# A change to a kernel

A Trainium2 kernel in raw Bass. Each change is traced through the code before it is run; then its result is given, and at the end why.

## The inputs

The reference program's inputs, by name, type and shape:

~~~text
x: float32 [4, 512, 256]
ctx_1024: float32 [4, 512, 256]
L0_xattn_Wq: float32 [256, 256]
L0_xattn_bq: float32 [256]
L0_xattn_Wk: float32 [256, 256]
L0_xattn_bk: float32 [256]
L0_xattn_Wv: float32 [256, 256]
L0_xattn_bv: float32 [256]
L0_xattn_Wo: float32 [256, 256]
L0_xattn_bo: float32 [256]
L0_ffn_norm_w: float32 [256]
L0_ffn_wq: float32 [256, 2048]
L0_ffn_keys: float32 [8, 64, 2, 128]
L0_ffn_expert_down: float32 [4096, 256]
L0_ffn_expert_up: float32 [4096, 256]
~~~

## The kernel

This version passes the check below. Parts that the changes do not touch are left out, as marked.

~~~python
import numpy as np
import concourse.bass as bass
from concourse import mybir
from contextlib import ExitStack
F32 = mybir.dt.float32
BF16 = mybir.dt.bfloat16
I32 = mybir.dt.int32
U32 = mybir.dt.uint32
ALU = mybir.AluOpType
ACT = mybir.ActivationFunctionType
AX = mybir.AxisListType
B, S, D = 4, 512, 256
NT = B * S
P = 128
KD = D // P
H, DK = 16, 16
HG = 4
NG = B * H // HG
TB = S // P
NSLOT = 6
QPART = (0, 0, 1, 1, 0, 2)
KPART = (0, 1, 0, 1, 2, 0)
SK = NSLOT * DK
MR = 2
EPS = 1e-5
FH, NK, TOPK = 8, 64, 16
NE = NK * NK
HP = FH * 2
JL = NE // P
TILES = NT // P
CH = 2
TC = CH * P
TK = 16
BPT = P // TK
PAIR = 2
OJB = 4
TP = TK // PAIR
ROWS = [TOPK // (a + 1) for a in range(TOPK)]
NC = sum(ROWS)
SEGS = []
# ... lines 41 to 45 left out
GONE = float(np.float32(-3.0e38))
PBITS, LOW = 25, 7
TWO_ONES = float(np.uint32(0x3F803F80).view(np.float32))
class Arena:
    def __init__(self, tensor, words):
        self.tensor, self.words, self.at = tensor, words, 0
    def take(self, words, dt=F32):
        a = self.at
        self.at += (words + 7) // 8 * 8
        assert self.at <= self.words, self.at
        v = self.tensor[:, a:a + words]
        return v if dt == F32 else v.bitcast(dt)
def build(nc, x, ctx_in, Wq, bq, Wk, bk, Wv, bv, Wo, bo, norm_w, wq, keys, down, up, out):
    ctx = ExitStack()
    with ctx:
        def sem(name):
            return ctx.enter_context(nc.semaphore(name))
        parts_d = nc.dram_tensor("parts_d", (B, 2, 3, D, S), BF16, kind="Internal").ap()
        mrow_d = nc.dram_tensor("mrow_d", (NG, MR * HG, S), BF16, kind="Internal").ap()
        x1_d = nc.dram_tensor("x1_d", (NT, D), F32, kind="Internal").ap()
        xn_d = nc.dram_tensor("xn_d", (P, KD, NT + P), F32, kind="Internal").ap()
        downT_d = nc.dram_tensor("downT_d", (P, KD, JL, P), F32, kind="Internal").ap()
        tok_d = nc.dram_tensor("tok_d", (TILES * P, 5 * P), BF16, kind="Internal").ap()
        WORDS = 53200
        mem = Arena(ctx.enter_context(nc.sbuf_tensor("mem", [P, WORDS], F32)), WORDS)
        psum = [ctx.enter_context(nc.psum_tensor(f"bank{i}", [P, 512], F32)) for i in range(8)]
# ... lines 72 to 158 left out
        SLOTS = NG + 2
        NA = 4
        LAST = NA - 1
        TASKS = ([("search", h) for h in range(FH)] +  [("choose", s) for s in range(4)] +
                 [("keys", 0)] + [("extract", s) for s in range(4)])
        def spread(n_tiles, first, steps):
            n = n_tiles * len(TASKS)
            return [(first + t * (steps - first) // n, t // len(TASKS), *TASKS[t % len(TASKS)]) for t in range(n)]
        BEGIN = (8 * 16 + 2, 10 * 16 + 10, 13 * 16 + 5, NG * 16 + 2)
        FIRST_HALF, OTHER_HALF, PARTS = (8, 11, 14, 16), (9, 11, 14, 17), (10, 13, 15)
# ... lines 169 to 175 left out
        before = [(0, "xT", (0, 0)), (0, "xT", (0, 1)), (0, "cT", (0, 0)), (0, "cT", (0, 1)), (0, "proj", (0, 0)),
                  (0, "proj", (0, 1)), (0, "proj", (0, 2)), (0, "proj", (0, 3)), (0, "v", (0, 0)), (0, "v", (0, 1))]
# ... lines 178 to 206 left out
        END = [(0, "oT", NG - 1), (0, "aT", (B - 1, 0)), (0, "aT", (B - 1, 1)), (0, "o", (B - 1, 0)), (0, "o", (B - 1, 1)),
               (4, "yT", (B - 1, 0)), (5, "yT", (B - 1, 1)), (6, "tok", LAST)]
        SIM_AT = (2, 4)
# ... lines 210 to 212 left out
        def place(name, index):
            e = order[(name, index)]
            return e % 2, e // 2, psum[6 + e % 2]
        def wait_taken(eng, name, index):
            bank, n, _ = place(name, index)
            eng.wait_ge(misc_read[bank], n + 1)
        def wait_filled(eng, name, index):
            bank, n, ps = place(name, index)
            eng.wait_ge(misc_full[bank], n + 1)
            return ps, misc_read[bank]
# ... lines 223 to 256 left out
        HBN = 8
# ... lines 258 to 295 left out
        def pool_splits(b, n):
            return n // 2 if b == 0 else 4 * b + n - 2
        def parts_ready(eng, b, n):
            if b == 0 and n % 2:
                eng.wait_ge(split_own, 4 * (n // 2 + 1))
            else:
                eng.wait_ge(split, 4 * (pool_splits(b, n) + 1))
        def sim_filled(eng, tile):
            if isinstance(tile, int) and tile < NA:
                if tile >= 0:
                    wait_filled(eng, "sim", (tile, 1))
            else:
                eng.wait_ge(sim_mm, tile * 2 - (2 * NA - 2))
        def sim_taken(eng, tile, n):
            if isinstance(tile, int) and tile < NA:
                wait_taken(eng, "sim", (tile, n))
            else:
                eng.wait_ge(sim_ev, tile * 2 - (2 * NA - 1 - n))
        def tok_filled(eng, tile):
            if isinstance(tile, int) and tile < NA:
                if tile >= 0:
                    wait_filled(eng, "tok", tile)
            else:
                eng.wait_ge(tok_mm, tile - (NA - 1))
        OWN = (0, 1, 2, 3, 6, 10, 14)
        def block_weighed(eng, c):
            if c in OWN:
                eng.wait_ge(ow_own, OWN.index(c) + 1)
            elif c >= 0:
                eng.wait_ge(ow_rdy, c + 1 - sum(o < c for o in OWN))
        def product_made(eng, k, q):
            if q % 2:
                eng.wait_ge(m_pool, k * 8 + (q // 2 + 1))
            else:
                eng.wait_ge(m_rdy, k * 8 + (q // 2 + 1))
        def at_least(eng, s, value):
            if isinstance(value, int) and value <= 0:
                return
            eng.wait_ge(s, value)
        class Steps:
            def __init__(self, eng, s):
                self.eng, self.s, self.n = eng, s, 0
            def count(self, instruction):
                instruction.then_inc(self.s, 1)
                self.n += 1
                return self.n
            def after(self, n):
                self.eng.wait_ge(self.s, n)
            def all(self):
                if self.n:
                    self.after(self.n)
            def restart(self):
                if self.n:
                    self.after(self.n)
                    self.eng.sem_clear(self.s)
                    self.n = 0
        def runs(eng, run):
            run(-1, 3, NA, 4, -1)
            run(2, 4, NA + 4, TILES - NA - 4, 2)
            run(6, 1, TILES, 0, 6)
            run(7, 1, TILES, 0, 7)
            run(8, 1, TILES, 0, 8)
        def on(k, lo, hi):
            return k is None or lo <= k <= hi
        FEW = 3
# ... lines 361 to 384 left out
        def back(k, par, kk, q, lag):
            q -= lag
            if q >= 0:
                return k, par, kk, q
            return k - 1, 1 - par, None if kk is None else kk - 1, q + 16
        def by_block(numbers):
            return numbers[:, 0:P], numbers[:, P:5 * P].rearrange("p (b c t) -> p b c t", b=BPT, c=4)
        def weighing(q, tt):
            own = oj[q // OJB % 2][:, q % OJB * TP:(q % OJB + 1) * TP]
            i0 = own.unsqueeze(1).to_broadcast([P, 3, TP, JL, PAIR])
            w = by_block(tt)[1][:, q % BPT, 1:4, :].rearrange("p w (a t) -> p w a t", a=TP)
            return i0, w.unsqueeze(3).to_broadcast([P, 3, TP, JL, PAIR])
        def stack(g, w, s):
            b, r = g // HG, g % HG
            tile, n, c = (qst, 0, QPART[s]) if w == "q" else (kst, 1, KPART[s])
            rows = parts_d[b, n, c, r * HG * DK:(r + 1) * HG * DK, :]
            return tile[g % 4][s * DK:(s + 1) * DK], rows.rearrange("(h d) t -> d h t", d=DK)
        block = ctx.enter_context(nc.Block())
        @block.sync
        def _(sp):
            def load_weight(n, src, done):
                sp.dma_start(w_sb[n], src.rearrange("(k p) n -> p k n", p=P)).then_inc(done, 16)
            def load_x(b):
                if b >= 3:
                    wait_taken(sp, "o", (b - 3, 1))
                sp.dma_start(x_sb[b % 3], x[b].rearrange("(t p) d -> p t d", p=P)).then_inc(x_ld[b % 3], 16)
                if b >= 2:
                    wait_taken(sp, "cT", (b - 2, 1))
                sp.dma_start(c_sb[b % 2], ctx_in[b].rearrange("(t p) d -> p t d", p=P)).then_inc(c_ld[b % 2], 16)
            def store_parts(b, n):
                parts_ready(sp, b, n)
                dst = parts_d[b, n % 2, :, (n // 2) * P:(n // 2 + 1) * P, :].rearrange("c p t -> p c t")
                sp.dma_start(dst, part[n % 2]).then_inc(part_wr[n], 16)
            def load_stacks(g, which=("q", "k")):
                b, r = g // HG, g % HG
                if g >= 4:
                    sp.wait_ge(pv_done, 4 * (g - 3))
                for w in which:
                    sp.wait_ge(part_wr[2 * (r // 2) + (w == "k")], 16 * (b + 1))
                    for s in range(NSLOT):
                        dst, src = stack(g, w, s)
                        sp.dma_start(dst, src).then_inc(st_ld[g % 4], 16)
            def relay_max(g):
                wait_taken(sp, "max", g)
                sp.dma_start(mrow_d[g], mrow[g % 2][0:MR * HG, :]).then_inc(mr_wr[g % 2], 16)
                sp.wait_ge(mr_wr[g % 2], 16 * (g // 2 + 1))
                sp.dma_start(qst[g % 4][SK:SK + MR], mrow_d[g].rearrange("(c h) t -> c h t", c=MR)).then_inc(mr_ld[g % 4], 16)
            def load_setup(n):
                if n < JL // 2:
                    if n >= 2:
                        wait_taken(sp, "down", n - 2)
                    src = down.rearrange("(p j) d -> p j d", j=JL)
                    sp.dma_start(dn_sb[n % 2], src[:, 2 * n:2 * n + 2, :]).then_inc(dn_ld[n % 2], 16)
                if n < HP // 2:
                    if n >= 2:
                        wait_taken(sp, "kyT", n - 2)
                    sp.dma_start(wq_sb[n % 2], wq.rearrange("(k p) n -> p k n", p=P)[:, :, n * 2 * P:(n + 1) * 2 * P])\
                      .then_inc(wq_ld[n % 2], 16)
                    sp.dma_start(ky_sb[n % 2][0:NK], keys[n]).then_inc(wq_ld[n % 2], 16)
            def store_sum(b, e):
                n = 2 * b + e
                rows = slice(b * S + e * TC, b * S + (e + 1) * TC)
                sp.wait_ge(e_out, 2 * (n + 1))
                sp.dma_start(x1_d[rows, :].rearrange("(t p) d -> p t d", p=P), x1[e]).then_inc(x1_wr[e], 16)
            def store_normed(b, e):
                n = 2 * b + e
                rows = slice(b * S + e * TC, b * S + (e + 1) * TC)
                wait_taken(sp, "yT", (b, e))
                sp.dma_start(xn_d[:, :, rows], xnT[e]).then_inc(xn_wr[e], 16)
                if n == HBN - 1:
                    sp.dma_start(xn_d[:, :, NT:NT + P], xnT[e][:, :, TC - P:TC]).then_inc(xn_wr[e], 16)
            def load_sim_input(tile):
                if not isinstance(tile, int) or tile > 0:
                    sim_filled(sp, tile - 1)
                sp.dma_start(xs, xn_d[:, :, bass.ds(tile * P, P)]).then_inc(xs_ld, 16)
            def store_choice(tile):
                if isinstance(tile, int) and tile < NA:
                    wait_taken(sp, "tok", tile)
                else:
                    sp.wait_ge(tok_ev, tile - (NA - 1))
                sp.dma_start(tok_d[bass.ds(tile * P, P), :], tokS).then_inc(tok_wr, 16)
# ... lines 466 to 516 left out
                    wait_taken(sp, "down", g)
                    sp.dma_start(downT_d[:, :, 2 * g:2 * g + 2, :], dT[g % 2]).then_inc(dT_wr[g % 2], 16)
                for tile in range(1, NA):
                    if g == BEGIN[tile] // 16:
                        store_choice(tile - 1)
            def load_choice(tile, r):
                if isinstance(tile, int):
                    block_weighed(sp, (tile - 3) * BPT - 1)
                    block_weighed(sp, (tile - 3) * BPT - 2)
                    at_least(sp, oh_rdy, (tile - 3) * BPT)
                sp.wait_ge(tok_wr, (tile + 1) * 16)
                sp.dma_start(tokT[r], tok_d[bass.ds(tile * P, P), :]).then_inc(tokT_ld[r], 16)
            JQ = JL // 4
            def load_down(i):
                sp.dma_start(downT[:, :, i * JQ:(i + 1) * JQ, :], downT_d[:, :, i * JQ:(i + 1) * JQ, :]).then_inc(dt_ld[i], 16)
            def load_up(i):
                src = up.rearrange("(p j) d -> p j d", j=JL)[:, i * JQ:(i + 1) * JQ, :]
                sp.dma_start(up_sb[:, i * JQ:(i + 1) * JQ, :], src).then_inc(up_ld[i], 16)
            for d in dT_wr:
                sp.wait_ge(d, 16 * (JL // 4))
            sp.wait_ge(pv_done, 4 * NG)
            load_choice(0, 0)
            load_choice(1, 1)
            load_sim_input(NA)
            load_down(0)
            load_down(1)
            def end(q):
                if q == 4:
                    for e in range(2):
                        store_sum(B - 1, e)
                        store_normed(B - 1, e)
                if q == 5:
                    for d in x1_wr:
                        sp.wait_ge(d, 16 * B)
                    sp.wait_ge(xn_wr[0], 16 * B)
                    sp.wait_ge(xn_wr[1], 16 * (B + 1))
                    load_up(0)
                    load_down(2)
                    load_up(1)
                    load_down(3)
                    load_up(2)
                    load_up(3)
                if q == 6:
                    store_choice(LAST)
            def run(*where):
                for q, k, par, kk, now in walk(*where):
                    if kk == -1:
                        end(q)
                    if q == 0 and on(kk, 1, 8):
                        at_least(sp, out_wr, (k - 1) * 16)
                        sp.dma_start(xr, x1_d[bass.ds((k - 1) * TC, TC), :].rearrange("(t p) d -> p t d", p=P))\
                          .then_inc(xr_ld, 16)
                    if q == 2 and on(kk, -1, 6):
                        at_least(sp, g_mm, k * 16)
                        sp.dma_start(xm[1 - par], xn_d[:, :, bass.ds((k + 1) * TC, TC)]).then_inc(xm_ld[1 - par], 16)
                    for tile in now["turn"]:
                        store_choice(tile)
                    for tile in now["fetch"]:
                        load_sim_input(tile)
                    if q == 6 and on(kk, 1, 8):
                        sp.wait_ge(fin_add, k)
                        dst = out.rearrange("b s d -> (b s) d")[bass.ds((k - 1) * TC, TC), :]
                        sp.dma_start(dst.rearrange("(t p) d -> p t d", p=P), xr).then_inc(out_wr, 16)
                    if q == 6 and on(kk, 0, 6):
                        load_choice(k * 2 + 3, 3 if par == 0 else 1)
                    if q == 15 and on(kk, -1, 5):
                        load_choice(k * 2 + 4, 0 if par == 0 else 2)
            runs(sp, run)
            sp.wait_ge(out_wr, 8 * 16)
        @block.gpsimd
        def _(pool):
            nc.gpsimd.memset(identf, 0.0).then_inc(consts, 1)
            nc.gpsimd.memset(ones, 1.0).then_inc(consts, 1)
            nc.gpsimd.memset(half, -0.5).then_inc(consts, 1)
            nc.gpsimd.memset(place_of[:, 0:1], NK << LOW).then_inc(econst, 1)
            nc.gpsimd.memset(place_of[:, 1:2], 1 << LOW).then_inc(econst, 1)
            nc.gpsimd.memset(one, 1.0).then_inc(econst, 1)
            nc.gpsimd.iota(pcode, pattern=[[0, FH], [1, NC]], base=8, channel_multiplier=0).then_inc(econst, 1)
            pool.wait_ge(consts, 3)
            nc.gpsimd.affine_select(out=identf, in_=identf, compare_op=ALU.not_equal, fill=1.0, base=0,
                                    pattern=[[-1, P]], channel_multiplier=1).then_inc(consts, 1)
            pool.wait_ge(consts, 4)
            nc.gpsimd.tensor_copy(identb, identf).then_inc(consts, 1)
            steps = Steps(pool, pool_step)
            def each_segment(o, first, second):
                heads = o.shape[1]
                for a, rows, n, at in SEGS:
                    i0 = first[:, :, a:a + rows].unsqueeze(3).to_broadcast([P, heads, rows, n])
                    i1 = second[:, :, 0:n].unsqueeze(2).to_broadcast([P, heads, rows, n])
                    to = o[:, :, at:at + rows * n].rearrange("p h (a b) -> p h a b", a=rows)
                    if rows == 1:
                        to, i0, i1 = to[:, :, 0, :], i0[:, :, 0, :], i1[:, :, 0, :]
                    yield to, i0, i1
            HH = FH // 2
            def candidates(u, half):
                heads = slice(half * HH, (half + 1) * HH)
                at_least(pool, st1, u * FH + (half + 1) * HH)
                if half == 0:
                    at_least(pool, key, u)
                for to, i0, i1 in each_segment(cand[:, heads], s16[:, heads, 0, :], s16[:, heads, 1, :]):
                    nc.gpsimd.tensor_tensor(to, i0, i1, ALU.add).then_inc(cnd, 1)
            def expert_numbers(u):
                if isinstance(u, int) and u == 0:
                    pool.wait_ge(pcd, 1)
                    pool.wait_ge(econst, 4)
                at_least(pool, key, u)
                steps.all()
                n0 = steps.count(nc.gpsimd.tensor_tensor(iw, i16, place_of.unsqueeze(1).unsqueeze(3)
                                                         .to_broadcast([P, FH, 2, TOPK]), ALU.mult))
                steps.after(n0)
                for to, i0, i1 in each_segment(cidx, iw[:, :, 0, :], iw[:, :, 1, :]):
                    nc.gpsimd.tensor_tensor(to, i0, i1, ALU.add).then_inc(cix, 1)
            def weight_parts(v):
                w, c = wpos, tok
                pool.wait_ge(dec_w, v + 1)
                tok_filled(pool, v - 1)
                steps.all()
                n = steps.count(nc.gpsimd.tensor_tensor(w, wf, one.to_broadcast([P, P]), ALU.mult))
                steps.after(n)
                n = steps.count(nc.gpsimd.tensor_scalar(w, w, 0.0, None, ALU.max))
                steps.after(n)
                n = steps.count(nc.gpsimd.tensor_copy(c[:, 2, :], w))
                steps.after(n)
                n = steps.count(nc.gpsimd.tensor_tensor(wres, w, c[:, 2, :], ALU.subtract))
                steps.after(n)
                n = steps.count(nc.gpsimd.tensor_copy(c[:, 3, :], wres))
                steps.after(n)
                nc.gpsimd.tensor_tensor(c[:, 4, :], wres, c[:, 3, :], ALU.subtract).then_inc(wsp, 1)
            def first_rstd(b):
                pool.wait_ge(ln_stat, 8 * (b + 1))
                nc.gpsimd.tensor_scalar(rstd[0], mv[:, :, 1], EPS, None, ALU.add).then_inc(ln_rstd, 1)
                pool.wait_ge(ln_rstd, 2 * b + 1)
                nc.gpsimd.tensor_tensor(rstd[1], rstd[0], half, ALU.pow).then_inc(ln_rstd, 1)
            def split_projection(b, n):
                e = pool_splits(b, n)
                f, c = proj[n % 2], part[n % 2]
                wait_taken(pool, "proj", (b, n))
                if b or n >= 2:
                    pool.wait_ge(part_wr[(n + 2) % 4], 16 * (b if n < 2 else b + 1))
                nc.gpsimd.tensor_copy(c[:, 0, :], f).then_inc(split, 1)
                pool.wait_ge(split, 4 * e + 1)
                nc.gpsimd.tensor_tensor(rest, f, c[:, 0, :], ALU.subtract).then_inc(split, 1)
                pool.wait_ge(split, 4 * e + 2)
                nc.gpsimd.tensor_copy(c[:, 1, :], rest).then_inc(split, 1)
                pool.wait_ge(split, 4 * e + 3)
                nc.gpsimd.tensor_tensor(c[:, 2, :], rest, c[:, 1, :], ALU.subtract).then_inc(split, 1)
            def second_scale(n):
                a, r, v1, v2, v3, s2 = chain
                base = 6 * n
                pool.wait_ge(e_stat, 4 * (n + 1))
                if n:
                    pool.wait_ge(e_out, 2 * n)
                nc.gpsimd.tensor_scalar(a, mve[:, :, 1], EPS, None, ALU.add).then_inc(e_scale, 1)
                pool.wait_ge(e_scale, base + 1)
                nc.gpsimd.tensor_tensor(r, a, half[:, 0:CH], ALU.pow).then_inc(e_scale, 1)
                pool.wait_ge(e_scale, base + 2)
                nc.gpsimd.tensor_tensor(v1, mve[:, :, 1], r, ALU.mult).then_inc(e_scale, 1)
                pool.wait_ge(e_scale, base + 3)
                nc.gpsimd.tensor_tensor(v2, v1, r, ALU.mult).then_inc(e_scale, 1)
                pool.wait_ge(e_scale, base + 4)
                nc.gpsimd.tensor_scalar(v3, v2, EPS, None, ALU.add).then_inc(e_scale, 1)
                pool.wait_ge(e_scale, base + 5)
                nc.gpsimd.tensor_tensor(v2, v3, half[:, 0:CH], ALU.pow).then_inc(e_scale, 1)
                pool.wait_ge(e_scale, base + 6)
                nc.gpsimd.tensor_tensor(s2, v2, r, ALU.mult).then_inc(e_fin, 1)
            def shift_x(b, t):
                if b == 0 and t == 0:
                    pool.wait_ge(o_ld, 6 * 16)
                pool.wait_ge(ln_out, 4 * (b + 1))
                nc.gpsimd.tensor_tensor(x_sb[b % 3][:, t, :], x_sb[b % 3][:, t, :], bo_sb, ALU.add).then_inc(x_bo, 1)
            def set_ones(i):
                pool.wait_ge(consts, 5 + i)
                two = kst[i][SK:SK + MR].rearrange("p h t -> p (h t)").bitcast(F32)
                nc.gpsimd.memset(two, TWO_ONES).then_inc(consts, 1)
            for i in range(4):
                set_ones(i)
            pool.wait_ge(consts, 9)
            first_rstd(0)
            pool.wait_ge(ln_out, 4)
            for i in range(2):
                nc.gpsimd.memset(v_sb[i][:, :, :, DK:32], 1.0).then_inc(consts, 1)
            for n in (0, 2):
                split_projection(0, n)
            numbers = p_sb[2].rearrange("p h t -> p (h t)")[:, 0:P * PAIR].bitcast(I32).rearrange("p (c t) -> p c t", c=P)
            nc.gpsimd.iota(numbers, pattern=[[1, P], [0, PAIR]], base=0, channel_multiplier=0).then_inc(iconst, 1)
            pool.wait_ge(iconst, 1)
            nc.gpsimd.tensor_copy(iota, numbers).then_inc(iconst, 1)
            for g in range(SLOTS):
                b, r = g // HG, g % HG
                if r == 0 and b + 1 < B:
                    first_rstd(b + 1)
                if g in PARTS:
                    weight_parts(PARTS.index(g))
                if g in FIRST_HALF:
                    steps.restart()
                    candidates(FIRST_HALF.index(g), 0)
                if r == 1 and b + 1 < B:
                    for n in range(4):
                        split_projection(b + 1, n)
                        shift_x(b, n)
                if g == NG - HG + 1:
                    for t in range(TB):
                        shift_x(B - 1, t)
                if g in OTHER_HALF:
                    candidates(OTHER_HALF.index(g), 1)
                    expert_numbers(OTHER_HALF.index(g))
                if r == 2 and b >= 1:
                    second_scale(2 * (b - 1))
                    second_scale(2 * (b - 1) + 1)
            def end(q):
                if q in (0, 1):
                    second_scale(2 * (B - 1) + q)
                if q == 3:
                    weight_parts(LAST)
            def weigh(c, par, q):
                pool.wait_ge(oj_rdy, c // OJB + 1)
                at_least(pool, c_mm, c - 1)
                i0, i1 = weighing(q, tokT[2 * (1 - par) + q // BPT])
                nc.gpsimd.tensor_tensor(ow[q % 2], i0, i1, ALU.mult).then_inc(ow_rdy, 1)
            def weigh_hidden(k, par, q):
                pool.wait_ge(g_act, k * 16 + (q + 1))
                if q == 1:
                    pool.wait_ge(c_ev, (k + 1) * 16)
                nc.gpsimd.tensor_tensor(gm[q % 4], gm[q % 4], coef[par][:, 2 * q:2 * q + 2, :], ALU.mult)\
                  .then_inc(m_pool, 1)
            def run(*where):
                for q, k, par, kk, now in walk(*where):
                    if on(kk, -1, 6) and (k + 1) * 16 + q not in OWN:
                        weigh((k + 1) * 16 + q, par, q)
                    if kk == -1:
                        end(q)
                    k1, p1, kk1, q1 = back(k, par, kk, q, 1)
                    if on(kk1, 0, 7) and q1 % 2:
                        weigh_hidden(k1, p1, q1)
                    for tile, half in now["sums"]:
                        candidates(tile, half)
                    for tile in now["numbers"]:
                        expert_numbers(tile)
                    for tile, kind, i in now["tasks"]:
                        if (kind, i) == ("extract", 3):
                            weight_parts(tile)
                steps.restart()
            runs(pool, run)
        @block.scalar
        def _(act):
            act.wait_ge(consts, 2)
            nc.scalar.activation(half_exp, ones[:, 0:1], ACT.Exp).then_inc(table, 1)
            def copy_numbers(ps, done):
                lows, rest = by_block(tokS)
                src = ps[:, 0:5 * P // 2].bitcast(BF16)
                nc.scalar.copy(lows, src[:, 0:P])
                nc.scalar.copy(rest, src[:, P:5 * P].rearrange("p (c b t) -> p b c t", c=4, b=BPT)).then_inc(done, 1)
            def take(name, index):
                if name in ("o", "oT"):
                    return
                ps, done = wait_filled(act, name, index)
                if name in ("xT", "cT"):
                    b, e = index
                    dst = xT if name == "xT" else cT
                    src = ps[:, :].rearrange("p (k t) -> p k t", k=KD)
                    nc.scalar.copy(dst[:, :, e * TC:(e + 1) * TC], src).then_inc(done, 1)
                elif name == "proj":
                    b, n = index
                    if b == 0 and n == 0:
                        act.wait_ge(w_ld, 6 * 16)
                    if b or n >= 2:
                        parts_ready(act, *((b, n - 2) if n >= 2 else (b - 1, n + 2)))
                    nc.scalar.activation(proj[n % 2], ps[:, :], ACT.Identity, bias=bqk[:, n % 2, n // 2:n // 2 + 1])\
                      .then_inc(done, 1)
                elif name == "v":
                    b, e = index
                    if b >= 2:
                        act.wait_ge(pv_done, 16 * (b - 1))
                    if b < 2 and e == 0:
                        act.wait_ge(consts, 11)
                    src = ps[:, :].rearrange("p (t h c) -> p t h c", t=CH, h=H)
                    for t in range(CH):
                        i = nc.scalar.copy(v_sb[b % 2][:, e * CH + t, :, 0:DK], src[:, t])
                    i.then_inc(done, 1)
                elif name == "max":
                    if index >= 2:
                        act.wait_ge(mr_wr[index % 2], 16 * (index // 2))
                    nc.scalar.copy(mrow[index % 2][0:MR * HG, :], ps[0:MR * HG, 0:S // 2].bitcast(BF16)).then_inc(done, 1)
                elif name == "aT":
                    b, e = index
                    src = ps[:, :].rearrange("p (k t) -> p k t", k=KD)
                    if b == 0 and e == 0:
                        act.wait_ge(o_ld, 6 * 16)
                    for c in range(KD):
                        i = nc.scalar.activation(aT[:, c, e * TC:(e + 1) * TC], src[:, c, :], ACT.Identity, bias=bvT[:, c:c + 1])
                    i.then_inc(done, 1)
                elif name == "yT":
                    b, e = index
                    if b == 0 and e == 0:
                        act.wait_ge(o_ld, 6 * 16)
                    if b >= 1:
                        act.wait_ge(xn_wr[e], 16 * b)
                    src = ps[:, :].rearrange("p (k t) -> p k t", k=KD)
                    for c in range(KD):
                        i = nc.scalar.activation(xnT[e][:, c, :], src[:, c, :], ACT.Copy, scale=nw[:, c:c + 1])
                    i.then_inc(done, 1)
                elif name == "down":
                    src = ps[:, :].rearrange("p (k j e) -> p k j e", k=KD, j=2)
                    if index >= 2:
                        act.wait_ge(dT_wr[index % 2], 16 * (index // 2))
                    nc.scalar.copy(dT[index % 2], src).then_inc(done, 1)
                elif name == "sim":
                    tile, n = index
                    if tile and n == 0:
                        act.wait_ge(st1, FH * tile)
                    nc.scalar.copy(sim[:, n * 512:(n + 1) * 512], ps[:, :]).then_inc(done, 1)
                elif name == "tok":
                    if index:
                        act.wait_ge(tok_wr, 16 * index)
                    copy_numbers(ps, done)
                elif name == "wqT":
                    if index >= 1:
                        wait_taken(act, "wqk", index - 1)
                    nc.scalar.copy(wqT, ps[:, :].rearrange("p (c k f) -> p c k f", c=2, k=KD)).then_inc(done, 1)
                elif name == "kyT":
                    nc.scalar.copy(kyT, ps[:, 0:2 * NK].rearrange("p (c n) -> p c n", c=2)).then_inc(done, 1)
                elif name == "wqk":
                    src = ps[:, 0:KD * 2 * NK].rearrange("p (k n) -> p k n", k=KD)
                    nc.scalar.copy(wqk[:, :, index * 2 * NK:(index + 1) * 2 * NK], src).then_inc(done, 1)
                else:
                    raise ValueError(name)
            def probabilities(g, i):
                n = 16 * g + i
                quad, hh = 4 * g + i // HG, i % HG
                act.wait_ge(t_full, n + 1)
                if quad >= 3 and hh == 0:
                    act.wait_ge(pv_done, quad - 2)
                if quad == 2 and hh == 0:
                    act.wait_ge(iconst, 2)
                nc.scalar.activation(p_sb[quad % 3][:, hh, :], psum[3 + n % 2][:, :], ACT.Exp, scale=DK ** -0.5)\
                  .then_inc(p_ready, 1)
            def take_average(g):
                act.wait_ge(pv_done, 4 * (g + 1))
                if g >= 2:
                    bank, n, _ = place("oT", g - 2)
                    act.wait_ge(misc_full[bank], n + 1)
                nc.scalar.copy(oT[g % 2], psum[5][:, :]).then_inc(o_ev, 1)
            for _, name, index in before:
                take(name, index)
                if (name, index) == ("proj", (0, 3)):
                    act.wait_ge(part_wr[1], 16)
                    for s in range(NSLOT):
                        dst, src = stack(0, "k", s)
                        nc.scalar.dma_start(dst, src).then_inc(st_ld[0], 16)
            for g in range(SLOTS):
                for i in range(16):
                    if 2 <= g < NG + 2:
                        probabilities(g - 2, i)
                    if i == 2 and g >= 3:
                        take_average(g - 3)
                    for _, name, index in [e for e in plan[g] if e[0] == i]:
                        take(name, index)
            take_average(NG - 1)
            def take_sim(tile, n):
                act.wait_ge(sim_mm, tile * 2 - (2 * NA - 1 - n))
                if n == 0:
                    at_least(act, st1, tile * FH)
                nc.scalar.copy(sim[:, n * 512:(n + 1) * 512], psum[0][:, :]).then_inc(sim_ev, 1)
            def take_tok(tile):
                tok_filled(act, tile)
                act.wait_ge(tok_wr, tile * 16)
                copy_numbers(psum[1], tok_ev)
            def gelu(g, q):
                act.wait_ge(g_mm, g + 1)
                bank = psum[4 + 3 * (q % 2)][:, :]
                if q % 2:
                    at_least(act, o_mm, g - 3)
                    nc.scalar.activation(gm[q % 4], bank.rearrange("p (j t) -> p j t", j=2), ACT.Gelu).then_inc(g_act, 1)
                else:
                    nc.scalar.activation(bank, bank, ACT.Gelu).then_inc(g_act, 1)
            def take_coef(k, par, q):
                act.wait_ge(c_mm, (k + 1) * 16 + (q + 1))
                if q == 0:
                    at_least(act, m_rdy, k * 8)
                    at_least(act, m_pool, k * 8)
                src = psum[2 + q % 2][:, :].rearrange("p (t j) -> p j t", j=JL)
                nc.scalar.copy(coef[1 - par][:, :, q * TK:(q + 1) * TK], src).then_inc(c_ev, 1)
            def take_out(k):
                act.wait_ge(o_mm, k * 16)
                nc.scalar.copy(outT, psum[6][:, :].rearrange("p (k t) -> p k t", k=KD)).then_inc(ot_ev, 1)
            def end(q):
                for _, name, index in [e for e in END if e[0] == q]:
                    take(name, index)
                if q - 1 in SIM_AT:
                    take_sim(NA, SIM_AT.index(q - 1))
            def run(*where):
                for q, k, par, kk, now in walk(*where):
                    if on(kk, 0, 7):
                        gelu(k * 16 + q, q)
                    k1, p1, kk1, q1 = back(k, par, kk, q, 1)
                    if on(kk1, -1, 6):
                        take_coef(k1, p1, q1)
                    if kk == -1:
                        end(q)
                    if q == 2 and on(kk, 1, 8):
                        take_out(k)
                    for tile in now["turn"]:
                        take_tok(tile)
                    for tile, n in now["mult"]:
# ... lines 921 to 923 left out
        def _(dve):
            def first_norm(b):
                xb = x_sb[b % 3]
                dve.wait_ge(x_ld[b % 3], 16 * (b // 3 + 1))
                for t in range(TB):
                    nc.vector.bn_stats(st6[:, t, :], xb[:, t, :]).then_inc(ln_stat, 1)
                if b:
                    dve.wait_ge(ln_rstd, 2 * b)
                for t in range(TB):
                    dve.wait_ge(ln_stat, 8 * b + t + 1)
                    nc.vector.bn_aggr(mv[:, t, :], st6[:, t, :]).then_inc(ln_stat, 1)
            def first_norm_apply(b):
                dve.wait_ge(ln_rstd, 2 * (b + 1))
                dve.wait_ge(ln_stat, 8 * (b + 1))
                if b:
                    wait_filled(dve, "xT", (b - 1, 1))
                for t in range(TB):
                    nc.vector.tensor_scalar(xn_sb[:, t, :], x_sb[b % 3][:, t, :], mv[:, t, 0:1], rstd[1][:, t:t + 1],
                                            ALU.subtract, ALU.mult).then_inc(ln_out, 1)
            def max_parts(g):
                m, n = mpart[g % 2], nmx[g % 2]
                dve.wait_ge(s_max, 16 * (g + 1))
                if g >= 2:
                    wait_filled(dve, "max", g - 2)
                nc.vector.tensor_copy(m[:, :, 0, :], n).then_inc(mp_done, 1)
                dve.wait_ge(mp_done, 3 * g + 1)
                nc.vector.tensor_tensor(mres, n, m[:, :, 0, :], ALU.subtract).then_inc(mp_done, 1)
                dve.wait_ge(mp_done, 3 * g + 2)
                nc.vector.tensor_copy(m[:, :, 1, :], mres).then_inc(mp_done, 1)
# ... lines 953 to 981 left out
            def second_norm(b, e):
                n = 2 * b + e
                if n == 0:
                    dve.wait_ge(split_own, 8)
                dve.wait_ge(e_fin, n + 1)
                dve.wait_ge(e_stat, 4 * (n + 1))
                if b:
                    wait_filled(dve, "yT", (b - 1, e))
                for t in range(CH):
                    nc.vector.tensor_scalar(y_sb[e][:, t, :], x1[e][:, t, :], mve[:, t, 0:1], chain[5][:, t:t + 1],
                                            ALU.subtract, ALU.mult).then_inc(e_out, 1)
            dve.wait_ge(econst, 4)
            nc.vector.tensor_scalar(pcode, pcode, PBITS, None, ALU.logical_shift_left).then_inc(pcd, 1)
            def bits(ap):
                return ap.bitcast(I32)
            steps = Steps(dve, dve_step)
            HH = FH // 2
# ... lines 999 to 1051 left out
            def first_keys(v):
                if isinstance(v, int) and v < NA:
                    return kA, taken[:, 0:HH]
                return (psum[5][:, 184:184 + P].rearrange("p (h n) -> p h n", h=FH),
                        psum[5][:, 312:312 + HH * NC].rearrange("p (h n) -> p h n", h=HH))
            def extract(v, s):
                wtop, low = first_keys(v)
                def tops(half, lo):
                    return [steps.count(nc.vector.max(o[:, h, lo:lo + 8], k[:, h, :]))
                            for h in range(half * HH, (half + 1) * HH) for k, o in ((wkey, wtop), (ikey, kB))][-1]
                def below(half):
                    hs = slice(half * HH, (half + 1) * HH)
                    steps.after(top_at[half])
                    low_at[half] = steps.count(nc.vector.tensor_tensor(
                        low, wkey[:, hs], wtop[:, hs, 7:8].to_broadcast([P, HH, NC]), ALU.is_lt))
                def keep(half):
                    hs = slice(half * HH, (half + 1) * HH)
                    steps.after(low_at[half])
                    kept_at[half] = steps.count(nc.vector.tensor_tensor(
                        pair[:, :, hs], pair[:, :, hs], low.unsqueeze(1).to_broadcast([P, 2, HH, NC]), ALU.mult))
# ... lines 1072 to 1103 left out
            def choose_experts(tile, kind, i):
                if kind == "search":
                    search(tile, i)
                elif kind == "candidates":
                    return
                elif kind == "choose":
# ... lines 1110 to 1116 left out
            def split_first(n):
                f, c, done = proj[n % 2], part[n % 2], 4 * (n // 2)
                wait_taken(dve, "proj", (0, n))
                if n >= 2:
                    dve.wait_ge(part_wr[n - 2], 16)
                nc.vector.tensor_copy(c[:, 0, :], f).then_inc(split_own, 1)
                dve.wait_ge(split_own, done + 1)
                nc.vector.tensor_tensor(rest_own, f, c[:, 0, :], ALU.subtract).then_inc(split_own, 1)
                dve.wait_ge(split_own, done + 2)
                nc.vector.tensor_copy(c[:, 1, :], rest_own).then_inc(split_own, 1)
                dve.wait_ge(split_own, done + 3)
                nc.vector.tensor_tensor(c[:, 2, :], rest_own, c[:, 1, :], ALU.subtract).then_inc(split_own, 1)
# ... lines 1129 to 1157 left out
            def end(q):
                if q in (2, 3):
                    second_norm(B - 1, q - 2)
                if q in (1, 2):
                    residual(B - 1, q - 1)
                if q in (1, 2):
                    choose_experts(LAST, *TASKS[len(TASKS) - 3 + q])
# ... lines 1165 to 1191 left out
            def weigh_hidden(k, par, q):
                dve.wait_ge(g_act, k * 16 + (q + 1))
                if q == 0:
                    dve.wait_ge(c_ev, (k + 1) * 16)
                at_least(dve, o_mm, k * 16 + (q - 3))
                nc.vector.tensor_tensor(gm[q % 4], psum[4 + 3 * (q % 2)][:, :].rearrange("p (j t) -> p j t", j=2),
                                        coef[par][:, 2 * q:2 * q + 2, :], ALU.mult).then_inc(m_rdy, 1)
            def add_residual(k):
                dve.wait_ge(fin_mm, k)
                dve.wait_ge(xr_ld, k * 16)
                nc.vector.tensor_tensor(xr, psum[1][:, :].rearrange("p (t d) -> p t d", t=CH), xr, ALU.add)\
                  .then_inc(fin_add, 1)
# ... lines 1204 to 1220 left out
            def mm(o, l, r, first=True, last=True):
                return nc.tensor.matmul(o, l, r, start=first, stop=last)
            def turn(o, i, ident):
                return nc.tensor.transpose(o, i, ident)
# ... lines 1225 to 1330 left out
            def scores(g, i):
                n = 16 * g + i
                if i == 0:
                    pe.wait_ge(st_ld[g % 4], 2 * NSLOT * 16 * (g // 4 + 1))
                if n >= 3:
                    pe.wait_ge(s_max, n - 2)
                hh, t = i // TB, i % TB
                mm(psum[n % 3][:, :], qst[g % 4][0:SK, hh, t * P:(t + 1) * P], kst[g % 4][0:SK, hh, :]).then_inc(s_full, 1)
            def turned_scores(g, i):
                n = 16 * g + i
                if i == 0:
                    pe.wait_ge(mr_ld[g % 4], 16 * (g // 4 + 1))
                if n >= 2:
                    pe.wait_ge(p_ready, n - 1)
                t, hh = i // HG, i % HG
                mm(psum[3 + n % 2][:, :], kst[g % 4][0:SK + MR, hh, t * P:(t + 1) * P], qst[g % 4][0:SK + MR, hh, :])\
                    .then_inc(t_full, 1)
# ... lines 1348 to 1376 left out
            def similarities(tile, n):
                if n == 0:
                    pe.wait_ge(xs_ld, tile * 16 + 16)
                    if tile > NA:
                        pe.wait_ge(key, tile)
                at_least(pe, sim_ev, tile * 2 + (n - 2 * NA))
                for k in range(KD):
                    last = mm(psum[0][:, :], xs[:, k, :], wqk[:, k, n * 512:(n + 1) * 512], k == 0, k == KD - 1)
                last.then_inc(sim_mm, 1)
            def turn_numbers(tile, k, q):
                pe.wait_ge(dec, tile + 1)
                pe.wait_ge(wsp, tile + 1)
                at_least(pe, tok_ev, tile - NA)
                at_least(pe, fin_add, k - 1 if q <= 3 else k)
                psb = psum[1][:, 0:5 * P // 2].bitcast(BF16)
                for c in range(5):
                    last = turn(psb[:, c * P:(c + 1) * P], tok[:, c, :], identb)
                last.then_inc(tok_mm, 1)
            def coefficients(k, q):
                c = (k + 1) * 16 + q
                pe.wait_ge(oh_rdy, c + 1)
                block_weighed(pe, c)
                at_least(pe, c_ev, c - 1)
                for t in range(TK):
                    for w in range(3):
                        a, e = t // PAIR, t % PAIR
                        last = mm(psum[2 + q % 2][:, t * JL:(t + 1) * JL], oh[q % 2][:, a, :, e], ow[q % 2][:, w, a, :, e],
                                  w == 0, w == 2)
                last.then_inc(c_mm, 1)
# ... lines 1406 to 1422 left out
            def output(k, kk, q):
                if kk == 0 and q % 4 == 0:
                    pe.wait_ge(up_ld[q // 4], 16)
                if q == 0:
                    at_least(pe, ot_ev, k)
                product_made(pe, k, q)
                for j in range(2):
                    for c in range(KD):
                        last = mm(psum[6][:, c * TC:(c + 1) * TC], up_sb[:, 2 * q + j, c * P:(c + 1) * P], gm[q % 4][:, j, :],
                                  q == 0 and j == 0 and c == 0, q == 15 and j == 1 and c == KD - 1)
                last.then_inc(o_mm, 1)
            def turn_output(k, turned):
                pe.wait_ge(ot_ev, k)
                at_least(pe, tok_ev, turned - (NA - 1))
                at_least(pe, fin_add, k - 1)
                for t in range(CH):
                    for c in range(KD):
                        last = turn(psum[1][:, t * D + c * P:t * D + (c + 1) * P], outT[:, c, t * P:(t + 1) * P], identf)
                last.then_inc(fin_mm, 1)
            def end(q):
                for _, name, index in [e for e in END if e[0] == q]:
                    event(name, index)
                if q in SIM_AT:
                    similarities(NA, SIM_AT.index(q))
# ... lines 1447 to 1465 left out
_INS = ["x", "ctx_1024", "L0_xattn_Wq", "L0_xattn_bq", "L0_xattn_Wk", "L0_xattn_bk", "L0_xattn_Wv", "L0_xattn_bv",
        "L0_xattn_Wo", "L0_xattn_bo", "L0_ffn_norm_w", "L0_ffn_wq", "L0_ffn_keys", "L0_ffn_expert_down",
        "L0_ffn_expert_up"]
def kernel(**inputs):
# ... lines 1470 to 1473 left out
    for name in _INS:
        a = np.ascontiguousarray(inputs[name])
        arrays[f"in_{name}"] = a
        args.append(nc.dram_tensor(f"in_{name}", a.shape, mybir.dt.from_np(a.dtype), kind="ExternalInput").ap())
    out = nc.dram_tensor("out_0", (B, S, D), F32, kind="ExternalOutput").ap()
# ... lines 1479 to 1482 left out
~~~

## The check

Each version is built for the chip and then run in the instruction-level simulator with its race detector on. The run must end, and the outputs must be finite and agree with the reference within bounds. A version can fail by a data race, a semaphore race, a deadlock, NaN or inf, wrong values, a read of memory that it has not written, or a refusal by the build. The simulator fills memory that was never written with NaN and refuses most reads of bytes that still belong to an earlier tile.

## Change 1, to the kernel above

~~~diff
--- before.py
+++ after.py
@@ -714,10 +714,13 @@
                     for n in range(4):
                         split_projection(b + 1, n)
                         shift_x(b, n)
+                        if n == 1 and g in OTHER_HALF:
+                            candidates(OTHER_HALF.index(g), 1)
+                            expert_numbers(OTHER_HALF.index(g))
                 if g == NG - HG + 1:
                     for t in range(TB):
                         shift_x(B - 1, t)
-                if g in OTHER_HALF:
+                if r != 1 and g in OTHER_HALF:
                     candidates(OTHER_HALF.index(g), 1)
                     expert_numbers(OTHER_HALF.index(g))
                 if r == 2 and b >= 1:
~~~

### Trace

1. The diff has two hunks' worth of edits, both in the `gpsimd` slot loop.
 - Inside the `if r == 1 and b + 1 < B:` block, after n == 1, it adds `candidates(OTHER_HALF.index(g), 1)` and `expert_numbers(...)` when `g in OTHER_HALF`. This touches `cand`, `iw`, `cidx` and semaphores `st1`, `cnd`, `cix`, `pool_step`, `key`.
 - The old call site changes from `if g in OTHER_HALF` to `if r != 1 and g in OTHER_HALF`. It touches the same buffers and semaphores.

2. Constants. NG = 4*16//4 = 16, so SLOTS = 18 and g runs 0..17. HG = 4, so r = g % 4 and b = g // 4. `OTHER_HALF` is (9, 11, 14, 17), serving tiles 0, 1, 2, 3. The (b, r) pairs are 9 → (2, 1), 11 → (2, 3), 14 → (3, 2), 17 → (4, 1).

3. Added call, g = 9. r == 1 and b + 1 = 3 < 4, so the block is entered. Pool issues split_projection(3,0), shift_x(2,0), split_projection(3,1), shift_x(2,1), then candidates(0,1) and expert_numbers(0), then splits 2 and 3 with their shifts. The old site is skipped, so the calls occur exactly once. Is anything needed by them not yet there? `candidates(0, 1)` waits `st1` at 0*8 + 2*4 = 8; `expert_numbers(0)` waits `pcd` 1, `econst` 4 and its own steps. All waits travel with the calls. The buffers `cand`, `iw` and `cidx` are not those of `split_projection` (`part`, `rest`) or `shift_x` (`x_sb`).

4. Could the earlier wait for `st1` 8 hold back splits 2 and 3 in a cycle? `BEGIN[0]` is 8*16 + 2, so the search of tile 0 starts in slot 8. Whether the Vector queue waits on batch 3's later splits, or on x1 of batch 2, before head 7 lies in `residual` and the left-out loop. This one stays open; printed lines neither show a cycle nor exclude it.

5. Old site, g = 11 and g = 14. r is 3 and 2, so `r != 1` holds and tiles 1 and 2 are served as before, once each.

6. g = 17. r == 1, so `r != 1 and g in OTHER_HALF` is false. Is the added site reached instead? It sits under `r == 1 and b + 1 < B`; b = 4, so 5 < 4 is false and the block is not entered. Neither site issues tile 3's calls. FIRST_HALF still holds 16, so `candidates(3, 0)` is issued, but `candidates(3, 1)` and `expert_numbers(3)` are not.

7. Does a later place supply them? Pool's `end(q)` for kk == -1 does `second_scale` and `weight_parts(LAST)` only. The `now["sums"]` and `now["numbers"]` tiles come from the left-out `walk`; the printed call is `run(-1, 3, NA, 4, -1)`, starting at tile NA = 4. The passing version issued tile 3 at g = 17, so a second issue in `run` would have duplicated increments there. Tile 3's second-half sums and its expert numbers are therefore absent.

8. Who depends on them? Each head-half of `candidates` raises `cnd` by one per segment, and `expert_numbers` raises `cix` by one per segment. After slot 17 `cnd` stops seven half-tiles in, and `cix` stops at three tiles. The Vector waits on those counts are in the left-out `make_keys`/`choose` lines, but the sums for heads 4..7 of tile 3 are what the keys are made from, across engines, so an ordered consumer needs the eighth half.

9. Could tile 4's sums fill the count? `candidates(4, 0)` first does `at_least(pool, key, 4)` and waits `st1` at 36. Tile 3's keys are held up, so `key` stays at 3. Also, Pool at q == 3 runs `weight_parts(3)`, which does `pool.wait_ge(dec_w, 4)`; tile 3's decode needs its choice. So Pool waits for Vector, and Vector waits for Pool sums that are not in Pool's stream ahead of that wait. PE's tok event for LAST and `store_choice(LAST)` then stall behind it too.

10. Other effects: no new operand or buffer appears, and `steps` numbering stays self-consistent because `restart` waits for its own count. No build rule is touched.

11. Weighing. The dropped calls at g = 17 are certain on every schedule. The exact Vector wait is unseen; with any counting wait the result is a standstill, and only an absent wait would give stale data instead. The question of step 4 is at most a possible cycle with the same outcome. Forecast: the run hangs on tile 3's missing sums.

Verdict before the run: it deadlocks (chance of passing: 2 in 100).

### Result

The version deadlocked.

~~~text
DeadlockException: Deadlock detected!
simulate(): machine quiescent with 32 timeline(s) still parked — deadlock:
  core 0 I-1151: parked on SemWait { wait: SyncWait { sync_type: semaphore, id: 142, ant_name: Some("e_stat"), wait_mode: sem_ge_imm, wait_value: Some(28), wait_reg: None }, receive_overhead_ns: 8 }
  core 0 I-11675: parked on SemWait { wait: SyncWait { sync_type: semaphore, id: 102, ant_name: Some("misc_read0"), wait_mode: sem_ge_imm, wait_value: Some(71), wait_reg: None }, receive_overhead_ns: 29 }
  core 0 I-3159: parked on SemWait { wait: SyncWait { sync_type: semaphore, id: 101, ant_name: Some("misc_full1"), wait_mode: sem_ge_imm, wait_value: Some(71), wait_reg: None }, receive_overhead_ns: 8 }
[cut]
~~~

## Trying a fix

Step 6: at g = 17 neither site issues tile 3's calls. In the cut message, `e_stat` 28 is `second_scale(6)` in Pool's `end(0)`, ahead of step 9's `weight_parts(LAST)`; Vector likely starves on `cnd`. The old site must serve g = 17; g = 9 keeps the move.

~~~diff
--- before.py
+++ after.py
@@ -721,5 +721,5 @@
                     for t in range(TB):
                         shift_x(B - 1, t)
-                if r != 1 and g in OTHER_HALF:
+                if (r != 1 or b + 1 >= B) and g in OTHER_HALF:
                     candidates(OTHER_HALF.index(g), 1)
                     expert_numbers(OTHER_HALF.index(g))
~~~

The new condition is the exact complement of the moved site's: slots 11, 14 and 17 use the old site and slot 9 the new one, so each tile's sums and numbers are issued once and `cnd` and `cix` reach their old totals. The open cycle at g = 9 did not occur, since Pool reached `end(0)` in the failed run. A late race from the new order is the remaining, small risk. Chance of passing: 93 in 100.

The patched version passed the check.

The run confirms that tile 3's calls were the fault and that no second one lay behind it; the patched version was not run on a chip. The patch cures the fault, adds no order beyond the change's own and gives up no part of it: slot 9 keeps the moved calls. That Vector starves on `cnd` is the try's guess at left-out waits, and the run does not show it. The printed code shows no other fault to mend.

## Why change 1 failed

The deciding rule is from the code: a `wait_ge` can pass only if the increments it counts are issued. Before the change, one site under `if g in OTHER_HALF:` alone served every listed slot, whatever r and b were, so slot 17 needed no case of its own. A chip would hang likewise (not run), as the Trainium skill's page "Debugging Trainium Hangs" lists unsatisfiable semaphore waits as a cause of hangs.

The trace in hindsight. Step 6 decided it.

Step 9 is false in "first does `at_least(pool, key, 4)`": the code waits for `st1` 36 first and `key` 4 after it. Its account of Pool stopping at "`weight_parts(3)`" is also off: Pool stops earlier, in `end(0)`, and does not reach that wait.

Steps 7 and 8 rested partly on the left-out `walk`, `make_keys` and `choose`. Step 4's doubt about the move in slot 9 is settled for the simulator: the patched version keeps that move and runs to the end.

To carry over. When a call is moved under a nested guard and its old site is narrowed, evaluate both conditions for every listed index, the last slots past NG included, and check that each index fires exactly once.
